# A change to a kernel

A Trainium2 kernel in Tile for eight cores. Each change is traced through the code before it is run; then its result is given, and at the end why.

## The inputs

From the reference program:

~~~python
kernel_name = 'mk_conv_seq_d1_conv_nchw512_3166ad'
_drawn_inputs = setup_float32
def setup_float32(seed: int = 0):
    np.random.seed(seed)
    _w = jnp.asarray
    def _rec_inputs():
        import jax
        import jax.numpy as jnp
        _gk = jax.random.key(0)
        x = 7.22e-05 + 1 * jax.random.normal(jax.random.fold_in(_gk, 1), (16, 512, 32, 32), jnp.float32)
        return x
    x = _rec_inputs()
    def _L0_conv_setup():
        import jax, jax.numpy as jnp
        import numpy as np
        import math
        C = 512
        G = 32
        EPS = 1e-05
        def _group_norm(x, gamma, beta):
            b, c, h, w = x.shape
            xg = x.reshape(b, G, c // G * h * w)
            mu = jnp.mean(xg, axis=-1, keepdims=True)
            var = jnp.var(xg, axis=-1, keepdims=True)
            xn = ((xg - mu) / jnp.sqrt(var + EPS)).reshape(b, c, h, w)
            return xn * gamma[None, :, None, None] + beta[None, :, None, None]
        key = jax.random.key(0)
        ks = jax.random.split(key, 7)
        B, H, W = (16, 32, 32)
        x = jax.random.normal(ks[0], (B, C, H, W), dtype=jnp.float32)
        gamma = jnp.ones((C,), dtype=jnp.float32)
        beta = jnp.zeros((C,), dtype=jnp.float32)
        fan = 1.0 / math.sqrt(C)
        qkv_w = jax.random.uniform(ks[1], (3 * C, C), minval=-fan, maxval=fan, dtype=jnp.float32)
        qkv_b = jax.random.uniform(ks[2], (3 * C,), minval=-fan, maxval=fan, dtype=jnp.float32)
        proj_w = jax.random.uniform(ks[3], (C, C), minval=-fan, maxval=fan, dtype=jnp.float32)
        proj_b = jax.random.uniform(ks[4], (C,), minval=-fan, maxval=fan, dtype=jnp.float32)
        return {'x': x, 'gamma': gamma, 'beta': beta, 'qkv_w': qkv_w, 'qkv_b': qkv_b, 'proj_w': proj_w, 'proj_b': proj_b}
    _L0_conv_all = _L0_conv_setup()
    _L0_conv_in = {k: v for k, v in _L0_conv_all.items() if k in ('gamma', 'beta', 'qkv_w', 'qkv_b', 'proj_w', 'proj_b', )}
    del _L0_conv_all
    return {
        "x": x,
        "L0_conv_gamma": _L0_conv_in["gamma"],
        "L0_conv_beta": _L0_conv_in["beta"],
        "L0_conv_qkv_w": _L0_conv_in["qkv_w"],
        "L0_conv_qkv_b": _L0_conv_in["qkv_b"],
        "L0_conv_proj_w": _L0_conv_in["proj_w"],
        "L0_conv_proj_b": _L0_conv_in["proj_b"],
    }
def setup_float32(seed=0):
    import zlib
    import numpy as np
    out = dict(_drawn_inputs(seed))
    spreads = {'L0_conv_gamma': (1.0, 0.6), 'L0_conv_beta': (0.0, 0.1)}
    factors = {'L0_conv_qkv_b': 3.791}
    for name, (base, spread) in spreads.items():
        noise = np.random.default_rng([zlib.crc32(name.encode()), seed]).standard_normal(out[name].shape)
        drawn = base * np.exp(spread * noise) if base else spread * noise
        out[name] = jnp.asarray(drawn.astype(out[name].dtype))
    for name, factor in factors.items():
        out[name] = (out[name] * factor).astype(out[name].dtype)
    return out
def setup_inputs():
    return {k: jnp.asarray(v).astype(jnp.bfloat16) for k, v in setup_float32(0).items()}
~~~

## The kernel

This version passes the check below.

~~~python
import math
from concourse import mybir, bass
from concourse.libnrt import PhysicalAddress, logical_to_physical_core_id, get_dma_mask_from_physical
ET = mybir.EngineType
AF = mybir.ActivationFunctionType
ALU = mybir.AluOpType
AX = mybir.AxisListType
BF = mybir.dt.bfloat16
F32 = mybir.dt.float32
I32 = mybir.dt.int32
SCALE = 1.0 / math.sqrt(512.0)
EPS = 1e-5
LOG_SUM_MAX = 30.0
def input_shard_spec():
    core = ("core_a", "core_b", "hbm")
    return {
        "x": (core, None, None, None),
        "L0_conv_proj_w": (core, None),
        "L0_conv_proj_b": (core,),
    }
def kernel(tc, ins, outs):
    nc = tc.nc
    out = outs[0]
    x = ins["x"]
    qkv_w, qkv_b = ins["L0_conv_qkv_w"], ins["L0_conv_qkv_b"]
    proj_w, proj_b = ins["L0_conv_proj_w"], ins["L0_conv_proj_b"]
    gamma, beta = ins["L0_conv_gamma"], ins["L0_conv_beta"]
    xr = x[:, :, :, :].rearrange("b (k p) h w -> b p k (h w)", p=128)
    own = out[:, :, :, :].rearrange("(r b) (k p) h w -> b k p r (h w)", p=128, b=2)
    wr = qkv_w[:, :].rearrange("(t k p) c -> t p k c", p=128, t=3)
    br = qkv_b[:].rearrange("(t k p) -> t p k", p=128, t=3)
    from contextlib import ExitStack
    with ExitStack() as es:
        sb = lambda name, bufs: es.enter_context(tc.sbuf_pool(name=name, bufs=bufs))
        const, wp, act2, act1, pp, pq, work, st = (
            sb("const", 1), sb("wp", 1), sb("act2", 2), sb("act1", 1), sb("pp", 2), sb("pq", 2),
            sb("work", 2), sb("st", 8))
        ps_s = es.enter_context(tc.psum_pool(name="ps_s", bufs=2))
        ps_m = es.enter_context(tc.psum_pool(name="ps_m", bufs=3))
        ps_t = es.enter_context(tc.psum_pool(name="ps_t", bufs=1))
        lands = [[const.tile([128, 7, 512], BF, name=f"land{h}{j}") for j in range(4)] for h in range(2)]
        land_aps = [l[:] for hl in lands for l in hl]
        every = const.tile([128, 8, 320], BF, name="every")
        group = [list(range(8))]
        xs = [const.tile([128, 4, 1024], BF, name=f"x{b}") for b in range(2)]
        wqk = wp.tile([128, 4, 2, 512], BF, name="wqk")
        wv = wp.tile([128, 4, 512], BF, name="wv")
        pw = wp.tile([64, 512], BF, name="pw")
        for k in range(3):
            nc.sync.dma_start(out=xs[0][:, k], in_=xr[0][:, k])
        for k in range(4):
            nc.sync.dma_start(out=wqk[:, k], in_=qkv_w[:, :].rearrange("(t k p) c -> k p t c", p=128, t=3)[k][:, 0:2])
        nc.sync.dma_start(out=xs[0][:, 3], in_=xr[0][:, 3])
        nc.sync.dma_start(out=wv[:], in_=wr[2])
        for k in range(0, 4, 2):
            nc.sync.dma_start(out=xs[1][:, k:k + 2], in_=xr[1][:, k:k + 2])
        cols = const.tile([128, 4, 4], BF, name="cols")
        for i, src in enumerate((gamma[:].rearrange("(k p) -> p k", p=128), beta[:].rearrange("(k p) -> p k", p=128),
                                 br[0], br[2])):
            nc.gpsimd.dma_start(out=cols[:, i], in_=src)
        nc.gpsimd.dma_start(out=pw[:], in_=proj_w[:, :])
        bprow = const.tile([1, 64], BF, name="bprow")
        nc.gpsimd.dma_start(out=bprow[:], in_=proj_b[:].rearrange("(o f) -> o f", o=1))
        ones = const.tile([128, 128], BF, name="ones")
        ident = const.tile([128, 128], BF, name="ident")
        grp = const.tile([128, 8, 16], F32, name="grp")
        mine = const.tile([128, 320], BF, name="mine")
        gmat = const.tile([128, 4, 512], BF, name="gmat")
        kq = const.tile([128, 4], F32, name="kq")
        mt = const.tile([128, 4, 512], BF, name="mt")
        crow = const.tile([128, 512], BF, name="crow")
        cvec = const.tile([128, 4], F32, name="cvec")
        warm = const.tile([128, 512], BF, name="warm")
        nc.vector.memset(warm[:], 0.0)
        nc.vector.memset(ones[:], 1.0)
        nc.vector.memset(grp[:], 1.0 / 16)
        nc.vector.memset(mine[:, 256:320], 0.0)
        nc.gpsimd.affine_select(out=grp[:], in_=grp[:], compare_op=ALU.is_ge, fill=0.0, base=0,
                                pattern=[[-16, 8], [0, 16]], channel_multiplier=1)
        nc.gpsimd.affine_select(out=grp[:], in_=grp[:], compare_op=ALU.is_ge, fill=0.0, base=15,
                                pattern=[[16, 8], [0, 16]], channel_multiplier=-1)
        nc.gpsimd.affine_select(out=ident[:], in_=ones[:], compare_op=ALU.is_equal, fill=0.0, base=0,
                                pattern=[[-1, 128]], channel_multiplier=1)
        def stats_chunk(b, k, bn, mv):
            for j in range(2):
                nc.vector.bn_stats(out=bn[:, k, j], in_=xs[b][:, k, j * 512:(j + 1) * 512])
            nc.vector.bn_aggr(out=mv[:, k], in_=bn[:, k])
        def stats_sums(b, k, acc):
            junk = work.tile([128, 1024], BF, name="junk")
            nc.scalar.activation(out=junk[:], in_=xs[b][:, k], func=AF.Copy, scale=1.0 / 1024, accum_out=acc[:, 0:1])
            nc.scalar.activation(out=junk[:], in_=xs[b][:, k], func=AF.Square, scale=1.0 / 32, accum_out=acc[:, 1:2])
        def moments(mv, ex, ks):
            nc.vector.tensor_tensor(out=ex[:, ks, 1], in0=mv[:, ks, 0], in1=mv[:, ks, 0], op=ALU.mult)
            nc.vector.tensor_copy(ex[:, ks, 0], mv[:, ks, 0])
            nc.vector.tensor_tensor(out=ex[:, ks, 1], in0=ex[:, ks, 1], in1=mv[:, ks, 1], op=ALU.add)
        groups = grp[:].rearrange("p a b -> p (a b)")
        def affine(ex, d, bv, ks):
            w = ks.stop - ks.start
            pg = ps_t.tile([128, 4, 2], F32, name="small")
            nc.tensor.matmul(pg[:, 0:w], lhsT=groups, rhs=ex[:, ks], start=True, stop=True)
            var = work.tile([128, 4], F32, name="var")[:, 0:w]
            gs = pg[:, 0:w]
            nc.scalar.activation(out=var, in_=gs[:, :, 0], func=AF.Square)
            nc.vector.tensor_tensor(out=var, in0=gs[:, :, 1], in1=var, op=ALU.subtract)
            nc.vector.tensor_scalar(out=var, in0=var, scalar1=0.0, scalar2=EPS, op0=ALU.max, op1=ALU.add)
            nc.scalar.activation(out=var, in_=var, func=AF.Ln)
            nc.scalar.activation(out=var, in_=var, func=AF.Exp, scale=-0.5)
            nc.vector.tensor_tensor(out=d[:, ks], in0=cols[:, 0, ks], in1=var, op=ALU.mult)
            nc.vector.tensor_tensor(out=bv[:, ks], in0=gs[:, :, 0], in1=d[:, ks], op=ALU.mult)
            nc.vector.tensor_tensor(out=bv[:, ks], in0=cols[:, 1, ks], in1=bv[:, ks], op=ALU.subtract)
        def normalize(b, ht, k, d, bv):
            nc.vector.tensor_scalar(out=ht[:, k], in0=xs[b][:, k], scalar1=d[:, k:k + 1], scalar2=bv[:, k:k + 1],
                                    op0=ALU.mult, op1=ALU.add)
        def evac(i, dst, src):
            if i % 2:
                nc.vector.tensor_copy(dst, src)
            else:
                nc.scalar.copy(out=dst, in_=src)
        def u_step(ht, pu, n, c2, c1):
            nc.tensor.matmul(pu, lhsT=gmat[:, c1, c2 * 128:(c2 + 1) * 128], rhs=ht[:, c1, n * 512:(n + 1) * 512],
                             start=(c1 == 0), stop=(c1 == 3))
        def u_out(u, pu, n, c2):
            dst = u[:, c2, n * 512:(n + 1) * 512]
            if c2 % 2:
                nc.vector.tensor_scalar(out=dst, in0=pu, scalar1=kq[:, c2:c2 + 1], scalar2=None, op0=ALU.add)
            else:
                nc.scalar.activation(out=dst, in_=pu, func=AF.Identity, bias=kq[:, c2:c2 + 1], scale=1.0)
        def project_u(ht, u, n, c2):
            pu = ps_m.tile([128, 512], F32, name="mm")[:]
            for c1 in range(4):
                u_step(ht, pu, n, c2, c1)
            u_out(u, pu, n, c2)
        def v_mm(ht, m):
            pv = ps_m.tile([128, 512], F32, name="mm")
            for c in range(4):
                nc.tensor.matmul(pv[:], lhsT=ht[:, c, m * 128:(m + 1) * 128], rhs=mt[:, c], start=(c == 0), stop=(c == 3))
            return pv
        def project_v(ht, v, m):
            pv = v_mm(ht, m)
            evac(m, v[:, m], pv[:])
        class Span:
            def __init__(self, ht, u, n0, w):
                self.ht, self.u, self.n0, self.w = ht, u, n0, w
                self.p = (pp if w == 512 else pq).tile([128, 8, w], BF, name=f"p{w}")
                self.q = work.tile([128, 2, w], BF, name=f"q{w}")
            def pair(self, j, between=None):
                n0, w = self.n0, self.w
                s = ps_s.tile([128, 2, 512], F32, name="s")
                for i in range(2):
                    m = 2 * j + i
                    if i and between:
                        between()
                    for c in range(4):
                        nc.tensor.matmul(s[:, i, 0:w], lhsT=self.ht[:, c, m * 128:(m + 1) * 128],
                                         rhs=self.u[:, c, n0:n0 + w], start=(c == 0), stop=(c == 3))
                nc.scalar.activation(out=self.p[:, 2 * j:2 * j + 2], in_=s[:, :, 0:w], func=AF.Exp, scale=SCALE)
                self.add(j)
            def add(self, j):
                q, p = self.q, self.p
                if j == 3 and self.w < 512:
                    return
                nc.vector.tensor_tensor(out=q[:, 1 if j else 0], in0=p[:, 2 * j], in1=p[:, 2 * j + 1], op=ALU.add)
                if j:
                    nc.vector.tensor_tensor(out=q[:, 0], in0=q[:, 0], in1=q[:, 1], op=ALU.add)
            def sums(self):
                lp = ps_t.tile([128, 512], F32, name="small")[:, 0:self.w]
                parts = [self.q[:, 0]] + ([self.p[:, 6], self.p[:, 7]] if self.w < 512 else [])
                for i, part in enumerate(parts):
                    nc.tensor.matmul(lp, lhsT=ones[:], rhs=part, start=(i == 0), stop=(i == len(parts) - 1))
                nc.scalar.activation(out=self.ln, in_=lp, func=AF.Ln)
                nc.scalar.activation(out=self.linv, in_=self.ln, func=AF.Exp, scale=-1.0)
            def total(self):
                self.ln = work.tile([128, 512], F32, name="ln")[:, 0:self.w]
                self.linv = work.tile([128, 512], F32, name="linv")[:, 0:self.w]
                self.sums()
            def largest(self, ext):
                nc.vector.tensor_reduce(out=ext, in_=self.ln[0:1], axis=AX.X, op=ALU.max, apply_absolute_value=True)
            def check(self, ext):
                self.total()
                self.largest(ext)
            def redo(self):
                ht, u, p = self.ht, self.u, self.p
                for t in range(self.w // 128):
                    n0 = self.n0 + t * 128
                    s = ps_s.tile([128, 2, 512], F32, name="s")
                    for i in range(2):
                        for c in range(4):
                            nc.tensor.matmul(s[:, i], lhsT=u[:, c, n0:n0 + 128], rhs=ht[:, c, i * 512:(i + 1) * 512],
                                             start=(c == 0), stop=(c == 3))
                    mx = work.tile([128, 1], F32, name="mx")
                    nc.vector.tensor_reduce(out=mx[:], in_=s[:], axis=AX.XY, op=ALU.max)
                    nc.vector.tensor_scalar(out=mx[:], in0=mx[:], scalar1=-SCALE, scalar2=None, op0=ALU.mult)
                    pn = work.tile([128, 1024], BF, name="junk")
                    nc.scalar.activation(out=pn[:], in_=s[:].rearrange("p a b -> p (a b)"), func=AF.Exp, scale=SCALE,
                                         bias=mx[:, 0:1])
                    for m in range(8):
                        tp = ps_t.tile([128, 128], BF, name="small")
                        nc.tensor.transpose(tp[:], pn[:, m * 128:(m + 1) * 128], ident[:])
                        nc.vector.tensor_copy(p[:, m, t * 128:(t + 1) * 128], tp[:])
                for j in range(4):
                    self.add(j)
                self.sums()
        def raise_flag(ext):
            flag = work.tile([1, 1], I32, name="flag")
            if ext.shape[-1] > 1:
                nc.vector.tensor_tensor(out=ext[:, 0:1], in0=ext[:, 0:1], in1=ext[:, 1:2], op=ALU.max)
            nc.vector.tensor_scalar(out=flag[:], in0=ext[:, 0:1], scalar1=LOG_SUM_MAX, scalar2=None, op0=ALU.is_gt)
            return flag
        def guard(flag, *spans, again=()):
            rv = nc.values_load(flag[0:1, 0:1], engines=(ET.PE, ET.Activation, ET.DVE), min_val=0, max_val=1)
            with tc.If(rv > 0):
                for span in spans:
                    span.redo()
                for span, v, ob, po in again:
                    av_mm(span, v, ob, po)
        def open_collective(n):
            return tc.collective(replica_groups=group, shared_outs=land_aps, sems=n, alternate_barrier_sems=True)
        def send(cc, sem, land, first, b, span, ob, o):
            dst = own[b, ob][:, :, span.n0:span.n0 + span.w]
            for arm in tc.SwitchCoreId([ET.Pool, ET.SP], n=256):
                base = arm.logical - arm.logical % 8
                rank = arm.logical % 8
                phys = lambda r: logical_to_physical_core_id(base + r, arm.node_id_4)
                t = PhysicalAddress.from_phys(phys(0), node_id=arm.node_id_4)
                if rank:
                    cc.remote_dma(land[:, rank - 1], o, remote_sem=sem, pid=t.pnc, routing_id=t.rid,
                                  dma_engine_mask=get_dma_mask_from_physical(arm.pa.phys, t.phys))
                else:
                    if first:
                        cc.wait_entry_barrier(synchronizes=land_aps)
                    tot = sum(get_dma_mask_from_physical(phys(r), t.phys).bit_count() for r in range(1, 8))
                    cc.wait_inc(sem, tot, acquire=[land])
                    nc.sync.dma_start(out=dst[:, 0], in_=o)
                    nc.sync.dma_start(out=dst[:, 1:8], in_=land)
        def av_mm(span, v, ob, po, ms=range(8)):
            for m in ms:
                nc.tensor.matmul(po, lhsT=v[:, m, ob * 128:(ob + 1) * 128], rhs=span.p[:, m],
                                 start=(m == 0), stop=(m == 7))
        def av_out(cc, b, span, ob, po):
            n0, w = span.n0, span.w
            t = work.tile([128, 512], F32, name="t")[:, 0:w]
            nc.vector.tensor_tensor(out=t, in0=po, in1=span.linv, op=ALU.mult)
            o = st.tile([128, 512], BF, name="o")[:, 0:w]
            nc.vector.scalar_tensor_tensor(out=o, in0=t, scalar=cvec[:, ob:ob + 1], in1=xs[b][:, ob, n0:n0 + w],
                                           op0=ALU.add, op1=ALU.add)
            if w == 512:
                k, land = n0 // 512 * 4 + ob, lands[n0 // 512][ob][:]
            else:
                k = n0 // 256 * 4 - 4 + ob
                land = lands[1][k // 2 - 2][:].rearrange("p r (a f) -> p a r f", a=2)[:, k % 2]
            send(cc, cc.sems[k], land, k == 0, b, span, ob, o)
        def attend(cc, b, span, v, ob):
            po = ps_m.tile([128, 512], F32, name="mm")[:, 0:span.w]
            av_mm(span, v, ob, po)
            av_out(cc, b, span, ob, po)
        with tc.manual_schedule(engines={ET.PE, ET.Activation, ET.DVE}):
            nc.scalar.preload_act_table_set("natural_log_exp_and_others")
            wps = ps_m.tile([128, 512], F32, name="mm")
            for _ in range(11):
                nc.tensor.matmul(wps[:], lhsT=warm[:, 0:128], rhs=warm[:], start=True, stop=True)
            mv = work.tile([128, 4, 2], F32, name="mv")
            bn = work.tile([128, 4, 2, 6], F32, name="bn")
            acc = work.tile([128, 2], F32, name="acc")
            ex = work.tile([128, 4, 2], F32, name="ex")
            d = work.tile([128, 4], F32, name="d")
            bv = work.tile([128, 4], F32, name="bv")
            stats_sums(0, 0, acc)
            stats_chunk(0, 1, bn, mv)
            nc.vector.tensor_copy(ex[:, 0], acc[:])
            stats_chunk(0, 2, bn, mv)
            moments(mv, ex, slice(1, 3))
            gps = [ps_s.tile([128, 2, 512], F32, name="s") for _ in range(2)]
            def gram(o):
                for c in range(4):
                    nc.tensor.matmul(gps[c // 2][:, c % 2], lhsT=wqk[:, o, 0, c * 128:(c + 1) * 128], rhs=wqk[:, o, 1],
                                     start=(o == 0), stop=(o == 3))
            gram(0)
            gram(1)
            affine(ex, d, bv, slice(0, 3))
            gram(2)
            gram(3)
            h0 = act2.tile([128, 4, 1024], BF, name="h")
            for c in range(4):
                nc.scalar.copy(out=gmat[:, c], in_=gps[c // 2][:, c % 2])
                if c < 3:
                    normalize(0, h0, c, d, bv)
            stats_chunk(0, 3, bn, mv)
            moments(mv, ex, slice(3, 4))
            u0 = act1.tile([128, 4, 1024], BF, name="u")
            wide = []
            pus = [ps_m.tile([128, 512], F32, name="mm")[:] for _ in range(3)]
            for c1 in range(4):
                if c1 == 3:
                    kqp = ps_t.tile([128, 4], F32, name="small")
                    for c in range(4):
                        for o in range(4):
                            nc.tensor.matmul(kqp[:, c:c + 1], lhsT=wqk[:, o, 1, c * 128:(c + 1) * 128],
                                             rhs=cols[:, 2, o:o + 1], start=(o == 0), stop=(o == 3))
                    nc.vector.tensor_copy(kq[:], kqp[:])
                for k in range(7):
                    if (c1, k) == (1, 4):
                        affine(ex, d, bv, slice(3, 4))
                        normalize(0, h0, 3, d, bv)
                    if k == len(pus):
                        wide.append(ps_s.tile([128, 2, 512], F32, name="s"))
                        pus += [wide[-1][:, 0], wide[-1][:, 1]]
                    u_step(h0, pus[k], k // 4, k % 4, c1)
            for k in range(7):
                u_out(u0, pus[k], k // 4, k % 4)
            project_u(h0, u0, 1, 3)
            pwT = wp.tile([128, 4, 64], BF, name="pwT")
            tps = ps_t.tile([128, 4, 64], BF, name="small")
            for k in range(4):
                nc.tensor.transpose(tps[:, k], pw[:, k * 128:(k + 1) * 128], ident[:64, :64])
            nc.vector.tensor_copy(pwT[:], tps[:])
            mv = work.tile([128, 4, 2], F32, name="mv")
            bn = work.tile([128, 4, 2, 6], F32, name="bn")
            ext = work.tile([1, 2], F32, name="ext")
            a0 = Span(h0, u0, 0, 512)
            a0.pair(0)
            stats_chunk(1, 0, bn, mv)
            mps = ps_m.tile([128, 4, 64], F32, name="mm")
            for c in range(4):
                for o in range(4):
                    nc.tensor.matmul(mps[:, c], lhsT=wv[:, o, c * 128:(c + 1) * 128], rhs=pwT[:, o],
                                     start=(o == 0), stop=(o == 3))
            rps = ps_t.tile([1, 64], F32, name="small")
            for o in range(4):
                nc.tensor.matmul(rps[:], lhsT=cols[:, 3, o:o + 1], rhs=pwT[:, o], start=(o == 0), stop=(o == 3))
            nc.vector.tensor_copy(mine[:, 0:256], mps[:].rearrange("p a b -> p (a b)"))
            nc.vector.tensor_tensor(out=mine[0:1, 256:320], in0=rps[:], in1=bprow[:], op=ALU.add)
            with tc.collective(replica_groups=group, shared_outs=[every[:]], sems=1, alternate_barrier_sems=True) as cc:
                inc = cc.remote_dma_broadcast_einops(every[:], mine[:], remote_sem=cc.sems[0], repeat="R p f -> S p R f")
                cc.wait_inc(cc.sems[0], inc, acquire=[every[:]])
            stats_chunk(1, 1, bn, mv)
            a0.pair(1)
            stats_chunk(1, 2, bn, mv)
            a0.pair(2)
            stats_chunk(1, 3, bn, mv)
            a0.pair(3)
            ex = work.tile([128, 4, 2], F32, name="ex")
            moments(mv, ex, slice(0, 4))
            d = work.tile([128, 4], F32, name="d")
            bv = work.tile([128, 4], F32, name="bv")
            h1 = act2.tile([128, 4, 1024], BF, name="h")
            a1 = Span(h0, u0, 512, 512)
            a1.pair(0)
            a1.pair(1, lambda: affine(ex, d, bv, slice(0, 4)))
            for k in range(4):
                nc.vector.tensor_copy(mt[:, k].rearrange("p (r f) -> p r f", r=8), every[:, :, k * 64:(k + 1) * 64])
            normalize(1, h1, 0, d, bv)
            normalize(1, h1, 1, d, bv)
            a1.pair(2)
            a0.check(ext[:, 0:1])
            normalize(1, h1, 2, d, bv)
            a1.pair(3)
            nc.vector.tensor_copy(crow[:].rearrange("p (r f) -> p r f", r=8), every[:, :, 256:320])
            v0 = act1.tile([128, 8, 512], BF, name="v")
            for m in range(3):
                project_v(h0, v0, m)
            normalize(1, h1, 3, d, bv)
            a1.check(ext[:, 1:2])
            flag = raise_flag(ext)
            for m in range(3, 5):
                project_v(h0, v0, m)
            cps = ps_t.tile([128, 4], F32, name="small")
            for k in range(4):
                nc.tensor.matmul(cps[:, k:k + 1], lhsT=crow[:, k * 128:(k + 1) * 128], rhs=ones[:, 0:1], start=True,
                                 stop=True)
            nc.vector.tensor_copy(cvec[:], cps[:])
            for m in range(5, 7):
                project_v(h0, v0, m)
            pv = v_mm(h0, 7)
            guard(flag, a0, a1)
            evac(7, v0[:, 7], pv[:])
            u1 = act1.tile([128, 4, 1024], BF, name="u")
            with open_collective(8) as cc:
                for n in range(2):
                    for c2 in range(4):
                        project_u(h1, u1, n, c2)
                        if c2 % 2:
                            attend(cc, 0, a0, v0, 2 * n + c2 // 2)
                b0 = Span(h1, u1, 0, 512)
                for j in range(4):
                    attend(cc, 0, a1, v0, j)
                    b0.pair(j)
            v1 = act1.tile([128, 8, 512], BF, name="v")
            ext = work.tile([1, 2], F32, name="ext")
            for m in range(3):
                project_v(h1, v1, m)
            b0.check(ext[:, 0:1])
            flag = raise_flag(ext[:, 0:1])
            for m in range(3, 7):
                project_v(h1, v1, m)
            pv = v_mm(h1, 7)
            guard(flag, b0)
            evac(7, v1[:, 7], pv[:])
            with open_collective(12) as cc:
                b1, b2 = Span(h1, u1, 512, 256), Span(h1, u1, 768, 256)
                ext = work.tile([1, 2], F32, name="ext")
                attend(cc, 1, b0, v1, 0)
                attend(cc, 1, b0, v1, 1)
                b1.pair(0)
                b1.pair(1)
                attend(cc, 1, b0, v1, 2)
                b1.pair(2)
                b1.pair(3)
                po = ps_m.tile([128, 512], F32, name="mm")
                av_mm(b0, v1, 3, po[:], range(4))
                b1.check(ext[:, 0:1])
                flag = raise_flag(ext[:, 0:1])
                av_mm(b0, v1, 3, po[:], range(4, 8))
                av_out(cc, 1, b0, 3, po[:])
                po = ps_m.tile([128, 512], F32, name="mm")[:, 0:256]
                av_mm(b1, v1, 0, po)
                guard(flag, b1, again=[(b1, v1, 0, po)])
                av_out(cc, 1, b1, 0, po)
                b2.pair(0)
                b2.pair(1)
                attend(cc, 1, b1, v1, 1)
                b2.pair(2)
                b2.pair(3)
                attend(cc, 1, b1, v1, 2)
                po = ps_m.tile([128, 512], F32, name="mm")[:, 0:256]
                b2.check(ext[:, 1:2])
                flag = raise_flag(ext[:, 1:2])
                av_mm(b1, v1, 3, po)
                av_out(cc, 1, b1, 3, po)
                po = ps_m.tile([128, 512], F32, name="mm")[:, 0:256]
                av_mm(b2, v1, 0, po)
                guard(flag, b2, again=[(b2, v1, 0, po)])
                av_out(cc, 1, b2, 0, po)
                for ob in range(1, 4):
                    attend(cc, 1, b2, v1, ob)
~~~

## The check

Each version is built for the chip and then run in the instruction-level simulator with its race detector on. The run must end, and the outputs must be finite and agree with the reference within bounds. A version can fail by a data race, a semaphore race, a deadlock, NaN or inf, wrong values, a read of memory that it has not written, or a refusal by the build. The simulator fills memory that was never written with NaN and refuses most reads of bytes that still belong to an earlier tile. Tile gives a tile its slot at its first write; tiles of one tag take their slots in the order in which the code first writes them, while other ready work may be reordered; a deadlock over slots is found when the kernel is built. The race detector takes semaphore waits and drains, with what follows from them, as order. Queue order serves between TensorE's matmuls and transposes, except in the row-tile case below; on another engine it does not order a compute instruction's write after an earlier compute instruction's read, whatever the distance. It also counts as data races, when nothing orders them, two engines on one PSUM bank and 32-partition quadrant, reads included; two matmuls from different row tiles of one tiling mode into one bank and quadrant; and two Pool instructions in which different Q7 cores both read or both write the same 16 partitions, the cores being counted from each operand's start partition. A wait on an engine's compute instruction covers its earlier compute instructions. Most reads of SBUF or PSUM bytes last written under another tensor's name are refused, padding included.

## Change 1, to the kernel above

~~~diff
--- before.py
+++ after.py
@@ -46,18 +46,22 @@
         wqk = wp.tile([128, 4, 2, 512], BF, name="wqk")
         wv = wp.tile([128, 4, 512], BF, name="wv")
         pw = wp.tile([64, 512], BF, name="pw")
-        for k in range(3):
+        cols = const.tile([128, 4, 4], BF, name="cols")
+        wqkr = qkv_w[:, :].rearrange("(t k p) c -> k p t c", p=128, t=3)
+        for k in range(2):
             nc.sync.dma_start(out=xs[0][:, k], in_=xr[0][:, k])
-        for k in range(4):
-            nc.sync.dma_start(out=wqk[:, k], in_=qkv_w[:, :].rearrange("(t k p) c -> k p t c", p=128, t=3)[k][:, 0:2])
-        nc.sync.dma_start(out=xs[0][:, 3], in_=xr[0][:, 3])
+        nc.sync.dma_start(out=cols[:, 0], in_=gamma[:].rearrange("(k p) -> p k", p=128))
+        nc.sync.dma_start(out=wqk[:, 0], in_=wqkr[0][:, 0:2])
+        nc.sync.dma_start(out=cols[:, 1], in_=beta[:].rearrange("(k p) -> p k", p=128))
+        for k in range(1, 4):
+            nc.sync.dma_start(out=wqk[:, k], in_=wqkr[k][:, 0:2])
+        for k in range(2, 4):
+            nc.sync.dma_start(out=xs[0][:, k], in_=xr[0][:, k])
         nc.sync.dma_start(out=wv[:], in_=wr[2])
         for k in range(0, 4, 2):
             nc.sync.dma_start(out=xs[1][:, k:k + 2], in_=xr[1][:, k:k + 2])
-        cols = const.tile([128, 4, 4], BF, name="cols")
-        for i, src in enumerate((gamma[:].rearrange("(k p) -> p k", p=128), beta[:].rearrange("(k p) -> p k", p=128),
-                                 br[0], br[2])):
-            nc.gpsimd.dma_start(out=cols[:, i], in_=src)
+        for i in range(2):
+            nc.gpsimd.dma_start(out=cols[:, 2 + i], in_=br[2 * i])
         nc.gpsimd.dma_start(out=pw[:], in_=proj_w[:, :])
         bprow = const.tile([1, 64], BF, name="bprow")
         nc.gpsimd.dma_start(out=bprow[:], in_=proj_b[:].rearrange("(o f) -> o f", o=1))
@@ -81,30 +85,38 @@
                                 pattern=[[16, 8], [0, 16]], channel_multiplier=-1)
         nc.gpsimd.affine_select(out=ident[:], in_=ones[:], compare_op=ALU.is_equal, fill=0.0, base=0,
                                 pattern=[[-1, 128]], channel_multiplier=1)
-        def stats_chunk(b, k, bn, mv):
-            for j in range(2):
+        def stats_chunk(b, k, bn, mv, halves=2):
+            for j in range(halves):
                 nc.vector.bn_stats(out=bn[:, k, j], in_=xs[b][:, k, j * 512:(j + 1) * 512])
-            nc.vector.bn_aggr(out=mv[:, k], in_=bn[:, k])
-        def stats_sums(b, k, acc):
-            junk = work.tile([128, 1024], BF, name="junk")
-            nc.scalar.activation(out=junk[:], in_=xs[b][:, k], func=AF.Copy, scale=1.0 / 1024, accum_out=acc[:, 0:1])
-            nc.scalar.activation(out=junk[:], in_=xs[b][:, k], func=AF.Square, scale=1.0 / 32, accum_out=acc[:, 1:2])
+            nc.vector.bn_aggr(out=mv[:, k], in_=bn[:, k, 0:halves])
+        def stats_sums(b, k, lo, acc):
+            junk = work.tile([128, 1024], BF, name="junk")[:, lo:1024]
+            src = xs[b][:, k, lo:1024]
+            nc.scalar.activation(out=junk, in_=src, func=AF.Copy, scale=1.0 / 1024, accum_out=acc[:, 0:1])
+            yield
+            nc.scalar.activation(out=junk, in_=src, func=AF.Square, scale=1.0 / 32, accum_out=acc[:, 1:2])
         def moments(mv, ex, ks):
             nc.vector.tensor_tensor(out=ex[:, ks, 1], in0=mv[:, ks, 0], in1=mv[:, ks, 0], op=ALU.mult)
             nc.vector.tensor_copy(ex[:, ks, 0], mv[:, ks, 0])
             nc.vector.tensor_tensor(out=ex[:, ks, 1], in0=ex[:, ks, 1], in1=mv[:, ks, 1], op=ALU.add)
         groups = grp[:].rearrange("p a b -> p (a b)")
-        def affine(ex, d, bv, ks):
+        def group_means(ex, ks):
             w = ks.stop - ks.start
-            pg = ps_t.tile([128, 4, 2], F32, name="small")
-            nc.tensor.matmul(pg[:, 0:w], lhsT=groups, rhs=ex[:, ks], start=True, stop=True)
+            pg = ps_t.tile([128, 4, 2], F32, name="small")[:, 0:w]
+            nc.tensor.matmul(pg, lhsT=groups, rhs=ex[:, ks], start=True, stop=True)
             var = work.tile([128, 4], F32, name="var")[:, 0:w]
-            gs = pg[:, 0:w]
-            nc.scalar.activation(out=var, in_=gs[:, :, 0], func=AF.Square)
+            nc.scalar.activation(out=var, in_=pg[:, :, 0], func=AF.Square)
+            return pg, var
+        def affine_begin(gs, var):
             nc.vector.tensor_tensor(out=var, in0=gs[:, :, 1], in1=var, op=ALU.subtract)
             nc.vector.tensor_scalar(out=var, in0=var, scalar1=0.0, scalar2=EPS, op0=ALU.max, op1=ALU.add)
             nc.scalar.activation(out=var, in_=var, func=AF.Ln)
             nc.scalar.activation(out=var, in_=var, func=AF.Exp, scale=-0.5)
+        def affine(ex, d, bv, ks):
+            means = group_means(ex, ks)
+            affine_begin(*means)
+            affine_end(*means, d, bv, ks)
+        def affine_end(gs, var, d, bv, ks):
             nc.vector.tensor_tensor(out=d[:, ks], in0=cols[:, 0, ks], in1=var, op=ALU.mult)
             nc.vector.tensor_tensor(out=bv[:, ks], in0=gs[:, :, 0], in1=d[:, ks], op=ALU.mult)
             nc.vector.tensor_tensor(out=bv[:, ks], in0=cols[:, 1, ks], in1=bv[:, ks], op=ALU.subtract)
@@ -260,45 +272,57 @@
                 nc.tensor.matmul(wps[:], lhsT=warm[:, 0:128], rhs=warm[:], start=True, stop=True)
             mv = work.tile([128, 4, 2], F32, name="mv")
             bn = work.tile([128, 4, 2, 6], F32, name="bn")
-            acc = work.tile([128, 2], F32, name="acc")
+            acc = work.tile([128, 2, 2], F32, name="acc")
             ex = work.tile([128, 4, 2], F32, name="ex")
             d = work.tile([128, 4], F32, name="d")
             bv = work.tile([128, 4], F32, name="bv")
-            stats_sums(0, 0, acc)
-            stats_chunk(0, 1, bn, mv)
-            nc.vector.tensor_copy(ex[:, 0], acc[:])
-            stats_chunk(0, 2, bn, mv)
-            moments(mv, ex, slice(1, 3))
             gps = [ps_s.tile([128, 2, 512], F32, name="s") for _ in range(2)]
+            h0 = act2.tile([128, 4, 1024], BF, name="h")
             def gram(o):
                 for c in range(4):
                     nc.tensor.matmul(gps[c // 2][:, c % 2], lhsT=wqk[:, o, 0, c * 128:(c + 1) * 128], rhs=wqk[:, o, 1],
                                      start=(o == 0), stop=(o == 3))
+            def gram_out(c):
+                nc.scalar.copy(out=gmat[:, c], in_=gps[c // 2][:, c % 2])
+            for _ in stats_sums(0, 0, 0, acc[:, 0]):
+                pass
+            stats_chunk(0, 1, bn, mv)
+            nc.vector.tensor_copy(ex[:, 0], acc[:, 0])
+            moments(mv, ex, slice(1, 2))
             gram(0)
-            gram(1)
-            affine(ex, d, bv, slice(0, 3))
-            gram(2)
-            gram(3)
-            h0 = act2.tile([128, 4, 1024], BF, name="h")
+            affine(ex, d, bv, slice(0, 2))
+            for o in range(1, 4):
+                gram(o)
+            kqp = ps_t.tile([128, 4], F32, name="small")
             for c in range(4):
-                nc.scalar.copy(out=gmat[:, c], in_=gps[c // 2][:, c % 2])
-                if c < 3:
+                for o in range(4):
+                    nc.tensor.matmul(kqp[:, c:c + 1], lhsT=wqk[:, o, 1, c * 128:(c + 1) * 128], rhs=cols[:, 2, o:o + 1],
+                                     start=(o == 0), stop=(o == 3))
+            for c in range(4):
+                gram_out(c)
+                if c < 2:
                     normalize(0, h0, c, d, bv)
-            stats_chunk(0, 3, bn, mv)
-            moments(mv, ex, slice(3, 4))
+            nc.vector.tensor_copy(kq[:], kqp[:])
+            stats_chunk(0, 2, bn, mv)
+            moments(mv, ex, slice(2, 3))
+            stats_chunk(0, 3, bn, mv, 1)
             u0 = act1.tile([128, 4, 1024], BF, name="u")
             wide = []
             pus = [ps_m.tile([128, 512], F32, name="mm")[:] for _ in range(3)]
             for c1 in range(4):
-                if c1 == 3:
-                    kqp = ps_t.tile([128, 4], F32, name="small")
-                    for c in range(4):
-                        for o in range(4):
-                            nc.tensor.matmul(kqp[:, c:c + 1], lhsT=wqk[:, o, 1, c * 128:(c + 1) * 128],
-                                             rhs=cols[:, 2, o:o + 1], start=(o == 0), stop=(o == 3))
-                    nc.vector.tensor_copy(kq[:], kqp[:])
                 for k in range(7):
-                    if (c1, k) == (1, 4):
+                    if (c1, k) == (0, 5):
+                        means = group_means(ex, slice(2, 3))
+                        sums = stats_sums(0, 3, 512, acc[:, 1])
+                        next(sums)
+                        affine_begin(*means)
+                        moments(mv, ex, slice(3, 4))
+                        next(sums, None)
+                        affine_end(*means, d, bv, slice(2, 3))
+                        normalize(0, h0, 2, d, bv)
+                        nc.vector.scalar_tensor_tensor(out=ex[:, 3], in0=ex[:, 3], scalar=0.5, in1=acc[:, 1], op0=ALU.mult,
+                                                       op1=ALU.add)
+                    if (c1, k) == (2, 1):
                         affine(ex, d, bv, slice(3, 4))
                         normalize(0, h0, 3, d, bv)
                     if k == len(pus):
~~~

### Trace

1. Hunks in order.
 - Loads: `cols` is declared earlier. Gamma and beta go to `cols[:, 0]` and `cols[:, 1]` on the sync queue, `br[0]` and `br[2]` to `cols[:, 2]` and `cols[:, 3]` on the Pool queue. `xs[0]` chunks 2 and 3 now load after all of `wqk`.
 - Helpers: `stats_chunk` gains `halves`; `stats_sums` becomes a generator with `lo`; `affine` is split into `group_means`, `affine_begin` and `affine_end`. Tags touched: `junk`, `var`, `small`.
 - Main block: `acc` becomes [128,2,2]; `h0` is declared earlier; the first affine covers chunks 0 and 1; `kqp` moves ahead of `gram_out`; chunk 2 is handled at (0,5) and chunk 3 at (2,1), the latter with half DVE and half ACT statistics.

2. Load bytes. `cols` is [128,4,4] BF, so index i holds four elements, 8 bytes per partition. Old order: gamma 0, beta 1, `br[0]` 2, `br[2]` 3. New: `cols[:, 2 + i]` from `br[2 * i]` gives i=0 → 2 from `br[0]`, i=1 → 3 from `br[2]`. The map is identical. Two queues write the tile, but in disjoint 8-byte ranges.

3. Is the gamma load legal on the sync queue? Both sides are bf16, so there is no cast, which the Trainium skill reserves for GpSimd-issued DMAs; it is neither an accumulate nor a transpose. The source steps by 128 elements in its last dim, so descriptors are per element: 128·4 over 16 engines is 32 each, far below 65,535. Slow, but legal.

4. Weights and x. `wqkr[k][:, 0:2]` is the same expression as before: k=0 once, then 1 to 3. `xs[0]`: k 0,1 then 2,3. All four chunks of each are written, and every reader uses the tile itself, so waits on the loads follow.

5. `stats_sums(0, 0, 0, acc[:, 0])` in a `for` with `pass`: trip one issues Copy and yields, the resume issues Square, then it stops. Both run. `acc[:, 0]` is a [128,2] view; its columns 0 and 1 receive sum(x)/1024 and sum(x²)/1024. `tensor_copy(ex[:, 0], acc[:, 0])` matches [128,2].

6. Chunk 3 numerics. `stats_chunk(0, 3, bn, mv, 1)` writes `bn[:, 3, 0]` only, and `bn_aggr` reads `bn[:, 3, 0:1]`, so the unwritten `bn[:, 3, 1]` stays unread. `mv[:, 3]` is the mean and variance of elements 0..511. `moments` gives `ex[:, 3]` = (m, m²+v) over 512. The ACT half covers `lo=512`, scale 1/1024 and (1/32)², so `acc[:, 1]` is half the mean of the second half in both columns. `0.5*ex + acc` is the full-chunk mean and second moment. Correct.

7. Is each `ex` column written before its matmul?
 - Chunks 0:2: `ex[:, 0]` by the copy, `ex[:, 1]` by `moments(slice(1, 2))`, both before `affine(ex, d, bv, slice(0, 2))`.
 - Chunk 2: `moments(mv, ex, slice(2, 3))` stands before the u loop, ahead of `group_means` at (0,5).
 - Chunk 3: the `scalar_tensor_tensor` at (0,5) precedes `affine` at (2,1).
 Later writes to `ex[:, 3]` touch other bytes than the earlier PE reads of 0:2 and 2. Shapes: w=2 gives rhs and out [128,2,2]; w=1 gives [128,1,2].

8. Tag `small`, one bank, one slot. First writes: pg(0:2), `kqp`, pg(2), pg(3), then `tps`.
 - `kqp` waits for pg(0:2)'s last reader, the DVE product `in0=gs[:, :, 0]` in `affine_end`, issued earlier. That chain needs ACT Ln and Exp, which stand ahead of `gram_out` on ACT.
 - pg(2) at (0,5) waits for `tensor_copy(kq[:], kqp[:])`. On DVE that follows normalize 0 and 1, which need only the first affine. PE had already issued the `kqp` matmuls. No cycle.
 - pg(3) at (2,1) waits for `affine_end(*means, ...)`, issued at (0,5). No `small` tile is written between.

9. Does the (0,5) interleaving lock ACT against DVE? ACT: Square(var), Copy(sums), Ln, Exp, Square(sums). DVE: subtract, tensor_scalar, three moments ops, three affine_end ops, normalize 2, scalar_tensor_tensor. Subtract needs Square(var); Ln needs tensor_scalar; affine_end needs Exp; the last needs Square(sums). Every edge points backward in program order. Copy(sums) may wait for the `xs[0][:, 3]` load, which depends on none of these. The accumulator is not requested by Ln or Exp between the two sums, and each sum belongs to its own instruction.

10. PSUM banks. ps_s 2×2, ps_m 3, ps_t 1: eight, unchanged. At (0,3) `wide[0]` takes `gps[0]`'s slot after `gram_out(0)` and `gram_out(1)`; at (0,5) `wide[1]` takes `gps[1]`'s after 2 and 3. All four copies are issued before the loop. ACT reading a `gps` bank while PE writes `kqp` is another bank. In pg, ACT's Square finishes before DVE's subtract, because subtract reads `var`; Ln and Exp read SBUF only. No two engines meet on the bank.

11. `kqp` groups: for each c, four matmuls, start at o=0, finished before the next c. The next `start` clears bits of the bank, not data, so the earlier finished columns keep their sums. Inputs `wqk[:, o, 1]` and `cols[:, 2]` are loaded.

12. u loop. c1=0 reads `h0[:, 0]`, c1=1 `h0[:, 1]`, both normalized before; c1=2 reads `h0[:, 2]`, normalized at (0,5); c1=3 reads `h0[:, 3]`, normalized at (2,1). Accumulation groups of the seven `pus` each own a bank, so the inserted `small` matmuls do not disturb them. `kq` is written before any `u_out`.

13. Work slots, two each. `var` is written three times here; the third takes the first's slot, whose last reader at `affine_end` is done. `junk` second tile writes 512..1023 and nothing reads it; `redo` writes its whole `pn` before reading. The later `mv`, `bn`, `ex`, `d` and `bv` tiles keep their two-slot rotation.

14. Closures. `affine` calls `affine_end`, defined below it but before any call. The `a1.pair(1, lambda: affine(...))` use keeps its signature, and later `stats_chunk` calls default to `halves=2`.

15. Weighing: no step leaves a fault open. The riskiest new access is the `kqp` bank taken early within the single `small` slot, closed by `nc.vector.tensor_copy(kq[:], kqp[:])` ahead of (0,5); next is the half-and-half moment, closed by `scalar=0.5` against the 1/1024 scales. The forecast is that the version passes.

Verdict before the run: it passes the check (chance of passing: 92 in 100).

### Result

The version passed the check.

## Why change 1 passed

A near version deadlocked:

~~~text
concourse.bass_interp.DeadlockException: Deadlock detected!
Tile s_281 (needed by I-282, InstMatmult from kernel.py::126) is waiting for a slot of tag 's' (without tag= or offset=, a tile's tag is its name) of pool 'ps_s' (bufs=2); all of that tag's slots are held by s_199, s_278.
If the tiles on a line above must be live at the same time, raise bufs= for their tag or give some of them another tag.
Core 0, ins I-284, InstMatmult from kernel.py::105 deadlocked waiting for instruction I-282, InstMatmult from kernel.py::126 to start in instruction I-284
[cut]
~~~

From that version to this one (the hunks that bear on the fault; 4 others are left out):

~~~diff
--- before.py
+++ after.py
@@ -292,10 +299,10 @@
                     nc.tensor.matmul(kqp[:, c:c + 1], lhsT=wqk[:, o, 1, c * 128:(c + 1) * 128], rhs=cols[:, 2, o:o + 1],
                                      start=(o == 0), stop=(o == 3))
-            for c in range(2):
+            for c in range(4):
                 gram_out(c)
-                normalize(0, h0, c, d, bv)
+                if c < 2:
+                    normalize(0, h0, c, d, bv)
             nc.vector.tensor_copy(kq[:], kqp[:])
             stats_chunk(0, 2, bn, mv)
-            stats_sums(0, 3, 512, acc[:, 1])
             moments(mv, ex, slice(2, 3))
             stats_chunk(0, 3, bn, mv, 1)
@@ -305,16 +312,17 @@
             for c1 in range(4):
                 for k in range(7):
-                    if (c1, k) == (0, 6):
+                    if (c1, k) == (0, 5):
                         means = group_means(ex, slice(2, 3))
-                        gram_out(2)
-                        affine(*means, d, bv, slice(2, 3))
+                        sums = stats_sums(0, 3, 512, acc[:, 1])
+                        next(sums)
+                        affine_begin(*means)
                         moments(mv, ex, slice(3, 4))
+                        next(sums, None)
+                        affine_end(*means, d, bv, slice(2, 3))
+                        normalize(0, h0, 2, d, bv)
                         nc.vector.scalar_tensor_tensor(out=ex[:, 3], in0=ex[:, 3], scalar=0.5, in1=acc[:, 1], op0=ALU.mult,
                                                        op1=ALU.add)
-                        normalize(0, h0, 2, d, bv)
-                    if (c1, k) == (1, 4):
-                        means = group_means(ex, slice(3, 4))
-                        gram_out(3)
-                        affine(*means, d, bv, slice(3, 4))
+                    if (c1, k) == (2, 1):
+                        affine(ex, d, bv, slice(3, 4))
                         normalize(0, h0, 3, d, bv)
                     if k == len(pus):
~~~

The tightest place is tag `s`: two slots, both first held by the `gps` tiles, while the u loop asks for two more `s` tiles at `if k == len(pus):`, at k=3 and k=5 of c1=0. Those tiles can get slots only after every `gram_out` read of the matching `gps` tile.

Here `for c in range(4):` with `gram_out(c)` issues all four copies before the u loop. So `gps[0]` and `gps[1]` have their last reads queued on ACT ahead of the first `u_step`, and those copies wait only for matmuls already issued.

The near version copied only c=0 and c=1 there. It placed `gram_out(2)` at (0,6) and `gram_out(3)` at (1,4). `gps[1]` serves c=2 and 3, so its slot stays held past (0,5), where the second `wide` tile is needed by a `u_step`. The PE order is fixed by `tc.manual_schedule`, and `group_means` for (0,6) sits behind that matmul. The message fits: `s_281` waits, the slots are held by `s_199` and `s_278`, likely `gps[1]` and the first `wide` tile, and a later PE matmul waits for the blocked one to start. The rule comes from the message and the checker's slot description.

On a chip. No chip run of this version is shown, and a pass in the simulator leaves that open.

The trace in hindsight. The forecast was right. Step 10 decided it: "All four copies are issued before the loop" frees both `gps` slots before (0,3) and (0,5). Step 9's backward-edge check covers the ACT and DVE interleaving, and step 8 covers the single `small` slot; the pass settles both for the checker.

Step 15 ranked the `kqp` bank as the riskiest access; the near version's failure was in tag `s`, which step 10 had already closed.

Step 13's "`var` is written three times here" counts the tiles of the changed lines; the `var` tile of `a1.pair(1, lambda: affine(...))` comes later and is a fourth in the kernel. The slot argument stands.

To carry over. When copies out of PSUM tiles move relative to a loop that first writes new tiles of the same tag, list each slot's last reader and check that it is issued before the first write that needs the slot, under a fixed engine order.
